# Separate key and value stores in the projection's table writer, and a new tail for the last window in `store_all` and `out_rows`

A Trainium2 kernel in raw Bass, reviewed for correctness before it was run.

## The reference

~~~python
import numpy as np
import jax
import jax.numpy as jnp
def _softmax(x, axis=-1):
    return jax.nn.softmax(x, axis=axis)
def _gelu(x):
    return jax.nn.gelu(x, approximate=True)
def _silu(x):
    return jax.nn.silu(x)
def _sigmoid(x):
    return jax.nn.sigmoid(x)
def _layernorm(x, axis=-1, eps=1e-05):
    m = jnp.mean(x, axis=axis, keepdims=True)
    v = jnp.var(x, axis=axis, keepdims=True)
    return (x - m) / jnp.sqrt(v + eps)
def _scatter_add(tgt, idx, src, axis=0):
    return tgt.at[idx].add(src)
def _segment_sum(src, seg, n):
    return jax.ops.segment_sum(src, seg, n)
kernel_name = 'mk_gnn_resnorm_d2_gnn_r16_554ca6'
def setup_inputs(seed: int=0):
    np.random.seed(seed)
    _w = jnp.asarray
    def _rec_inputs():
        import jax
        import jax.numpy as jnp
        _gk = jax.random.key(seed)
        x = -0.0003713 + 1 * jax.random.normal(jax.random.fold_in(_gk, 1), (6250, 256), jnp.float32)
        src = jax.random.randint(jax.random.fold_in(_gk, 2), (100000,), 0, 6250, jnp.int32)
        dst = jnp.minimum((6250 * jax.random.uniform(jax.random.fold_in(_gk, 3), (100000,)) ** 2.0).astype(jnp.int32), 99999)
        _o = jnp.argsort(dst, stable=True)
        src = src[_o]
        dst = dst[_o]
        edge_type_3 = jax.random.randint(jax.random.fold_in(_gk, 12), (100000,), 0, 3, jnp.int32)
        node_type_4 = jax.random.randint(jax.random.fold_in(_gk, 13), (6250,), 0, 4, jnp.int32)
        return (x, src, dst, edge_type_3, node_type_4)
    x, src, dst, edge_type_3, node_type_4 = _rec_inputs()
    def _L0_gnn_setup():
        import jax, jax.numpy as jnp
        import numpy as np
        N_NODES = 3125
        key = jax.random.key(seed)
        k1, k2, k3 = jax.random.split(key, 3)
        x = jax.random.normal(k1, (N_NODES, 256), dtype=jnp.float32)
        W = jax.random.normal(k2, (256, 256), dtype=jnp.float32) * (1.0 / np.sqrt(256))
        edge_index = jax.random.randint(k3, (2, 100000), 0, N_NODES, dtype=jnp.int64)
        return {'x': x, 'W': W, 'edge_index': edge_index}
    _L0_gnn_all = _L0_gnn_setup()
    _L0_gnn_in = {k: v for k, v in _L0_gnn_all.items() if k in ('W',)}
    del _L0_gnn_all
    def _L1_gnn_setup():
        import jax, jax.numpy as jnp
        import numpy as np
        import math
        L, H, HD, D = (3, 8, 32, 256)
        TN, TE = (4, 3)
        def _layer_norm(x, g, b, eps=1e-05):
            m = jnp.mean(x, axis=-1, keepdims=True)
            v = jnp.var(x, axis=-1, keepdims=True)
            return (x - m) / jnp.sqrt(v + eps) * g + b
        def _typed_transform(xh, W, types):
            out = jnp.zeros_like(xh)
            for t in range(W.shape[0]):
                y = jnp.einsum('mhd,hde->mhe', xh, W[t])
                out = jnp.where((types == t)[:, None, None], y, out)
            return out
        N, E = (1250, 20000)
        key = jax.random.key(seed)
        ks = jax.random.split(key, 16)
        inp = {}
        inp['x'] = jax.random.normal(ks[0], (N, D), dtype=jnp.float32)
        inp['edge_index'] = jax.random.randint(ks[1], (2, E), 0, N)
        inp['edge_type'] = jax.random.randint(ks[2], (E,), 0, TE)
        inp['node_type'] = jax.random.randint(ks[3], (N,), 0, TN)
        inp['W_Q'] = jax.random.normal(ks[4], (L, TN, H, HD, HD), dtype=jnp.float32) * 0.02
        inp['W_K'] = jax.random.normal(ks[5], (L, TN, H, HD, HD), dtype=jnp.float32) * 0.02
        inp['W_V'] = jax.random.normal(ks[6], (L, TN, H, HD, HD), dtype=jnp.float32) * 0.02
        inp['W_E'] = jax.random.normal(ks[7], (L, TE, H, HD, HD), dtype=jnp.float32) * 0.02
        inp['mu'] = jnp.ones((L, H, TE), dtype=jnp.float32)
        inp['Wo'] = jax.random.normal(ks[8], (L, D, D), dtype=jnp.float32) * 0.02
        inp['bo'] = jnp.zeros((L, D), dtype=jnp.float32)
        inp['ln1_g'] = jnp.ones((L, D), dtype=jnp.float32)
        inp['ln1_b'] = jnp.zeros((L, D), dtype=jnp.float32)
        inp['ln2_g'] = jnp.ones((L, D), dtype=jnp.float32)
        inp['ln2_b'] = jnp.zeros((L, D), dtype=jnp.float32)
        inp['w1'] = jax.random.normal(ks[9], (L, D, 4 * D), dtype=jnp.float32) * 0.02
        inp['b1'] = jnp.zeros((L, 4 * D), dtype=jnp.float32)
        inp['w2'] = jax.random.normal(ks[10], (L, 4 * D, D), dtype=jnp.float32) * 0.02
        inp['b2'] = jnp.zeros((L, D), dtype=jnp.float32)
        inp['out_g'] = jnp.ones((D,), dtype=jnp.float32)
        inp['out_b'] = jnp.zeros((D,), dtype=jnp.float32)
        return inp
    _L1_gnn_all = _L1_gnn_setup()
    _L1_gnn_in = {k: v for k, v in _L1_gnn_all.items() if k in ('W_Q', 'W_K', 'W_V', 'W_E', 'mu', 'Wo', 'bo', 'ln1_g', 'ln1_b', 'ln2_g', 'ln2_b', 'w1', 'b1', 'w2', 'b2', 'out_g', 'out_b')}
    del _L1_gnn_all
    return {'x': x, 'src': src, 'dst': dst, 'edge_type_3': edge_type_3, 'node_type_4': node_type_4, 'L0_gnn_W': _L0_gnn_in['W'], 'L1_gnn_W_Q': _L1_gnn_in['W_Q'], 'L1_gnn_W_K': _L1_gnn_in['W_K'], 'L1_gnn_W_V': _L1_gnn_in['W_V'], 'L1_gnn_W_E': _L1_gnn_in['W_E'], 'L1_gnn_mu': _L1_gnn_in['mu'], 'L1_gnn_Wo': _L1_gnn_in['Wo'], 'L1_gnn_bo': _L1_gnn_in['bo'], 'L1_gnn_ln1_g': _L1_gnn_in['ln1_g'], 'L1_gnn_ln1_b': _L1_gnn_in['ln1_b'], 'L1_gnn_ln2_g': _L1_gnn_in['ln2_g'], 'L1_gnn_ln2_b': _L1_gnn_in['ln2_b'], 'L1_gnn_w1': _L1_gnn_in['w1'], 'L1_gnn_b1': _L1_gnn_in['b1'], 'L1_gnn_w2': _L1_gnn_in['w2'], 'L1_gnn_b2': _L1_gnn_in['b2'], 'L1_gnn_out_g': _L1_gnn_in['out_g'], 'L1_gnn_out_b': _L1_gnn_in['out_b']}
def reference(x, src, dst, edge_type_3, node_type_4, L0_gnn_W, L1_gnn_W_Q, L1_gnn_W_K, L1_gnn_W_V, L1_gnn_W_E, L1_gnn_mu, L1_gnn_Wo, L1_gnn_bo, L1_gnn_ln1_g, L1_gnn_ln1_b, L1_gnn_ln2_g, L1_gnn_ln2_b, L1_gnn_w1, L1_gnn_b1, L1_gnn_w2, L1_gnn_b2, L1_gnn_out_g, L1_gnn_out_b):
    import jax
    import jax.numpy as jnp
    def _L0_gnn_ref(x, W, edge_index):
        import jax, jax.numpy as jnp
        import numpy as np
        N_NODES = 3125
        N = x.shape[0]
        src, dst = (edge_index[0], edge_index[1])
        h = x @ W
        deg = jax.ops.segment_sum(jnp.ones_like(dst, dtype=h.dtype), dst, num_segments=N)
        deg_inv_sqrt = jnp.where(deg > 0, jax.lax.rsqrt(jnp.maximum(deg, 1)), 0.0)
        norm = deg_inv_sqrt[src] * deg_inv_sqrt[dst]
        msgs = h[src] * norm[:, None]
        out = jax.ops.segment_sum(msgs, dst, num_segments=N)
        return out
    def _L1_gnn_ref(x, edge_index, edge_type, node_type, W_Q, W_K, W_V, W_E, mu, Wo, bo, ln1_g, ln1_b, ln2_g, ln2_b, w1, b1, w2, b2, out_g, out_b):
        import jax, jax.numpy as jnp
        import numpy as np
        import math
        L, H, HD, D = (3, 8, 32, 256)
        TN, TE = (4, 3)
        def _layer_norm(x, g, b, eps=1e-05):
            m = jnp.mean(x, axis=-1, keepdims=True)
            v = jnp.var(x, axis=-1, keepdims=True)
            return (x - m) / jnp.sqrt(v + eps) * g + b
        def _typed_transform(xh, W, types):
            out = jnp.zeros_like(xh)
            for t in range(W.shape[0]):
                y = jnp.einsum('mhd,hde->mhe', xh, W[t])
                out = jnp.where((types == t)[:, None, None], y, out)
            return out
        N = x.shape[0]
        src, dst = (edge_index[0], edge_index[1])
        scale = math.sqrt(HD)
        for l in range(L):
            xh = x.reshape(N, H, HD)
            Q = _typed_transform(xh, W_Q[l], node_type)
            K = _typed_transform(xh, W_K[l], node_type)
            V = _typed_transform(xh, W_V[l], node_type)
            q_dst = Q[dst]
            kt = _typed_transform(K[src], W_E[l], edge_type)
            scores = jnp.sum(q_dst * kt, axis=-1) / scale
            scores = scores * mu[l].T[edge_type]
            m = jax.ops.segment_max(scores, dst, num_segments=N)
            m = jnp.maximum(m, -1000000000.0)
            e = jnp.exp(scores - m[dst])
            s = jax.ops.segment_sum(e, dst, num_segments=N)
            w = e / (s[dst] + 1e-10)
            agg = jax.ops.segment_sum(V[src] * w[..., None], dst, num_segments=N)
            attn = agg.reshape(N, D) @ Wo[l] + bo[l]
            x = _layer_norm(x + attn, ln1_g[l], ln1_b[l])
            h = jax.nn.gelu(x @ w1[l] + b1[l], approximate=False) @ w2[l] + b2[l]
            x = _layer_norm(x + h, ln2_g[l], ln2_b[l])
        return _layer_norm(x, out_g, out_b)
    edge_index = jnp.stack([src, dst])
    x = _layernorm(x + _L0_gnn_ref(x, L0_gnn_W, edge_index), axis=-1)
    x = _layernorm(x + _L1_gnn_ref(x, edge_index, edge_type_3, node_type_4, L1_gnn_W_Q, L1_gnn_W_K, L1_gnn_W_V, L1_gnn_W_E, L1_gnn_mu, L1_gnn_Wo, L1_gnn_bo, L1_gnn_ln1_g, L1_gnn_ln1_b, L1_gnn_ln2_g, L1_gnn_ln2_b, L1_gnn_w1, L1_gnn_b1, L1_gnn_w2, L1_gnn_b2, L1_gnn_out_g, L1_gnn_out_b), axis=-1)
    return x
_drawn_inputs = setup_inputs
def setup_inputs(seed=0):
    import zlib
    import numpy as np
    out = dict(_drawn_inputs(seed))
    spreads = {'L1_gnn_mu': (1.0, 0.6),
     'L1_gnn_bo': (0.0, 0.1),
     'L1_gnn_ln1_g': (1.0, 0.2),
     'L1_gnn_ln1_b': (0.0, 0.1),
     'L1_gnn_ln2_g': (1.0, 0.2),
     'L1_gnn_ln2_b': (0.0, 0.1),
     'L1_gnn_b1': (0.0, 0.1),
     'L1_gnn_b2': (0.0, 0.1),
     'L1_gnn_out_g': (1.0, 0.2),
     'L1_gnn_out_b': (0.0, 0.1)}
    factors = {'L1_gnn_W_Q': 8.0,
     'L1_gnn_W_K': 8.0,
     'L1_gnn_W_V': 5.497,
     'L1_gnn_W_E': 8.0,
     'L1_gnn_Wo': 5.616}
    for name, (base, spread) in spreads.items():
        noise = np.random.default_rng([zlib.crc32(name.encode()), seed]).standard_normal(out[name].shape)
        drawn = base * np.exp(spread * noise) if base else spread * noise
        out[name] = jnp.asarray(drawn.astype(out[name].dtype))
    for name, factor in factors.items():
        out[name] = (out[name] * factor).astype(out[name].dtype)
    return out
~~~

## The kernel before

This version passed the check below.

Parts that the change does not touch are left out, as marked.

~~~python
import concourse.bass as bass
from concourse import mybir
from contextlib import ExitStack
import math
F32 = mybir.dt.float32
I32 = mybir.dt.int32
BF16 = mybir.dt.bfloat16
U8 = mybir.dt.uint8
ALU = mybir.AluOpType
ACT = mybir.ActivationFunctionType
AX = mybir.AxisListType
PE_ENGINE = mybir.EngineType.PE
DVE_ENGINE = mybir.EngineType.DVE
ACT_ENGINE = mybir.EngineType.Activation
P = 128
N, E, D = 6250, 100000, 256
LAYERS, HEADS, HD = 3, 8, 32
NODE_TYPES, EDGE_TYPES = 4, 3
HIDDEN = 4 * D
WINDOWS = 50
FILLED = -(-N // P)
NPAD = WINDOWS * P
TYPE_STEP = 8192
NOWHERE = 8191
TILES = 16
DUOS = TILES // 2
NT = 832
BLOCKS = NT // TILES
PAIRS = NT // 2
RING = 16
TURNS = PAIRS // RING
ROUNDS = BLOCKS // 2
TRIO = [k % 3 for k in range(RING - 1)] + [1]
TRIO_BACK = [next(d for d in range(1, RING) if TRIO[k - d] == TRIO[k]) for k in range(RING)]
TURN_BANKS, IOTA_BANK = 2, 2
assert E // P + WINDOWS <= NT and N <= TYPE_STEP and NPAD < NOWHERE and NT % (2 * TILES) == 0 and TURNS % 2 == 0 and ROUNDS == TURNS
CHUNKS = -(-(NT + 1) // P)
GROUP = 2 * P
BIG = 3.0e38
FLOOR = -1.0e9
EPS = 1e-5
SOFT_EPS = 1e-10
UHEAD = HD + 1
UROW = HEADS * UHEAD
SLOT = D + UROW
ROWS = WINDOWS + 2
FIRST_ROW, ZERO_ROW, UNREAD_ROW = ROWS, ROWS + 2, ROWS + 3
SUM_BANK, SUM_BANKS = 4, 4
RESET = 8
MARKS = CHUNKS * P // TILES
LOT = 8
LOT_DUOS = LOT // 2
WORDS = 3 * LOT
LOTS = 2 * 55
GCN_WORDS = 2 * LOT
GCN_LOTS = 2 * 54
PROJ = 2 + EDGE_TYPES
REC_PEN, REC_FIRST, REC_LAST, REC_CROSS = 0, 129, 257, 385
CROSS = 2 * TILES + 1
REC_CARRY = REC_CROSS + 2 * CROSS
REC = REC_CARRY + 1
# ... lines 62 to 75 left out
IN_RANGE = "windows are clamped to 0..WINDOWS-1 where the words are computed"
# ... lines 77 to 80 left out
SUM_TOP = (SUM_BANK + SUM_BANKS - 1) * 512
ROW_TOP = UNREAD_ROW * UROW
EVAC_TOPS = [SUM_TOP] * LOT + [ROW_TOP] * LOT
PE_TOPS = [ROW_TOP] * LOT + [SUM_TOP] * 2 * LOT
RSQRT_SIGNALS = 11
SEED = 0x5F3759DF
# ... lines 87 to 100 left out
def constants(nc, g):
    with ExitStack() as ctx:
        diff = ctx.enter_context(nc.sbuf_tensor("diff", [P, P], I32))
        type_rows = ctx.enter_context(nc.sbuf_tensor("type_rows", [WINDOWS, P], I32))
        type_rows_f = ctx.enter_context(nc.sbuf_tensor("type_rows_f", [WINDOWS, P], F32))
        type_col = ctx.enter_context(nc.sbuf_tensor("type_col", [P, WINDOWS], F32))
        made = ctx.enter_context(nc.semaphore("const_made"))
        masks = ctx.enter_context(nc.semaphore("const_masks"))
        cleared = ctx.enter_context(nc.semaphore("const_cleared"))
        loaded = ctx.enter_context(nc.semaphore("const_loaded"))
        turned = ctx.enter_context(nc.semaphore("const_turned"))
# ... lines 112 to 161 left out
def index_tiles(nc, g):
    with ExitStack() as ctx:
        def sb(name, shape, dt=F32):
            return ctx.enter_context(nc.sbuf_tensor(name, shape, dt))
        def sem(name):
            s = ctx.enter_context(nc.semaphore(name))
# ... lines 168 to 171 left out
        CHUNK = 5
        SHIFTS = (64, 32, 16, 8, 4, 2, 1)
        HIGH, LOW, QUARTERS = 32, 4, 4
        SETS = (range(0, 4), range(4, CHUNKS))
        raw = sb("ix_raw", [P, 3, CHUNKS, P], I32)
        MARK_WORDS = 9 * MARKS
# ... lines 178 to 241 left out
        LOADS = [(w0, min(w0 + 2 * CHUNK, N // P)) for w0 in range(0, N // P, 2 * CHUNK)]
# ... lines 243 to 247 left out
        FIRST, SECOND, EARLY, MIDDLE, BY_ACT = 6, 14, 32, 41, 25
        TURNED_BANKS = {0: (1, 6), 1: (1, 6), 2: (4, 5)}
        MIXED_BANKS = {0: (7, 3), 1: (7, 0), 2: (1, 6)}
# ... lines 251 to 259 left out
        K_COL, END_AT, DEG_AT = slice(0, 1), slice(64, 64 + WINDOWS), slice(128, 128 + WINDOWS)
        SET_BANK, TURN_BANK = (4, 0), (4, 5)
# ... lines 262 to 283 left out
        with nc.Block(no_gpsimd_drain=True) as block:
# ... lines 285 to 407 left out
            def _(act):
# ... lines 409 to 468 left out
                out_x(FILLED - 1, g.dis[:, FILLED - 1:FILLED])
                act.wait_ge(x_out, FILLED)
                act.nop().then_inc(scaled_too, 1)
            @block.vector
            def _(v):
# ... lines 474 to 505 left out
                END, START, COUNT, TILED, TEND, TST, OFF = range(7)
# ... lines 507 to 518 left out
                PAST, WIN, AT, BASE, WIN_P, BEYOND, WIN_NEXT, LIVE = range(8)
# ... lines 520 to 589 left out
                DEG, SAFE, ROOT, HALF = 7, 8, 9, 10
# ... lines 591 to 608 left out
                OWN, NEXT, LAST = range(3)
# ... lines 610 to 631 left out
                START_W, END_W, GOES_ON, MORE_THAN, WAS_FIRST, FIRST_OF, FIRST_BEFORE, TO_FIRST, TO_NEXT = range(9)
# ... lines 633 to 689 left out
AHEAD = 10
# ... lines 691 to 700 left out
GCN_EVAC = 3
BRING = 4
GCN_BATCHES = (7, 7, 7, 7, 7, 14)
GCN_IN_PASS = 3
X_LOT = 7
EARLY_LOTS = 5
assert sum(GCN_BATCHES) == FILLED and FILLED % X_LOT == 0
GCN_STARTS = [sum(GCN_BATCHES[:k]) for k in range(len(GCN_BATCHES) + 1)]
GCN_LISTS = [range(a, b) for a, b in zip(GCN_STARTS, GCN_STARTS[1:])]
READY_BY = E // P + 1
FIRST_PREPARED = (READY_BY + 8) // 2
TURN_HALVES, MIX_HALVES, SCALE_HALVES = (397, 400), (403, 405), (405, 407)
COPY_HALVES = (399, 402)
FIRST_NORMED = FIRST_PREPARED + GCN_BATCHES[0] + 2
GCN_NORMED = PAIRS + 2 - FIRST_NORMED
PEELED = 2
assert RING * (TURNS - PEELED) <= min(FIRST_PREPARED, TURN_HALVES[0]) and FIRST_PREPARED + GCN_STARTS[GCN_IN_PASS] == PAIRS
assert GCN_STARTS[2] <= GCN_NORMED < GCN_STARTS[3]
def gcn_edges(nc, g, gn):
    with ExitStack() as ctx:
        def sb(name, shape, dt=F32):
            return ctx.enter_context(nc.sbuf_tensor(name, shape, dt))
        def sem(name):
            s = ctx.enter_context(nc.semaphore(name))
# ... lines 725 to 748 left out
        CROSS_BANK, LAG_COPY = 3, 2
        AT_ENDS, AT_CROSS, AT_RECORD = 5, 8, 11
        flat = g.ps[:].rearrange("p b c -> p (b c)")
        with nc.Block(no_gpsimd_drain=True) as block:
            @block.sync
            def _(sp):
# ... lines 755 to 758 left out
                def store_hots(i, b):
# ... lines 760 to 764 left out
                    sp.dma_start(g.hot_t_d[bass.ds(blk, 1)].rearrange("b p c -> (b p) c"),
                                 hot_t8[:, b].rearrange("p u e -> p (u e)")).then_inc(hot_t8_stored[b], 16)
                def turn(i, last=False):
                    if isinstance(i, int) and i == 1:
                        gn.pj.load_weights(sp)
# ... lines 770 to 795 left out
            def _(act):
                def evacuate(n, j, words, w):
# ... lines 798 to 802 left out
                    act.copy(dest, source).then_inc(evacuated, 1)
                def turn(i, last=False):
                    for k in range(2 if last else RING):
                        n, w = RING * i + k, 2 * (k % LOT_DUOS)
# ... lines 807 to 833 left out
            def _(t):
                def clear(bank):
                    return t.matmul(bank, g.zeros_b[:, 0:P], g.zeros_b[:, 0:D], start=True, stop=True, skip_group_check=True)
                def restart(columns):
# ... lines 838 to 882 left out
            def _(v):
# ... lines 884 to 888 left out
                SIGNALS = 5
# ... lines 890 to 983 left out
JOINT_SIGNALS = 3 + RSQRT_SIGNALS
# ... lines 985 to 994 left out
def row_norms(v, y, s, first, out, done):
# ... lines 996 to 998 left out
    d.then_inc(done, 1)
def both(vector):
    return vector[:, None, :].to_broadcast([P, 2, D])
STEPS = WINDOWS // 2
# ... lines 1003 to 1019 left out
BATCH = 10
BATCHES = -(-FILLED // BATCH)
def batch_of(k):
    return range(BATCH * k, min(BATCH * (k + 1), FILLED))
def step_of(n):
    return range(2 * n, 2 * n + windows_of(n))
# ... lines 1026 to 1036 left out
SCALE_SIGNALS = 3 + RSQRT_SIGNALS
# ... lines 1038 to 1047 left out
def gcn_batch(win):
    return next(k for k, some in enumerate(GCN_LISTS) if win in some)
def gcn_prepared(n):
    return min(FILLED, GCN_STARTS[GCN_IN_PASS] + 3 + (n + 1))
def gcn_scaled(n):
    return max(end for end in GCN_STARTS[GCN_IN_PASS:] if end <= max(gcn_prepared(n), GCN_STARTS[GCN_IN_PASS]))
class GcnRows:
    def __init__(self, nc, g, ctx):
        def sb(name, shape, dt=F32):
            return ctx.enter_context(nc.sbuf_tensor(name, shape, dt))
        def sem(name):
            s = ctx.enter_context(nc.semaphore(name))
            self.sems.append(s)
            return s
        def stage(name, shape):
# ... lines 1063 to 1067 left out
            axes = " ".join(f"a{k}" for k in range(len(shape) - 1))
            sizes = {f"a{k}": many for k, many in enumerate(shape[2:], 1)}
            return flat.rearrange(f"p ({axes}) -> p {axes}", **sizes)
        self.sems = []
        self.late = {"pj_xm": 0, "pj_xmt": 2 * HEADS * P, "pj_k": 4 * HEADS * P, "pj_v": 4 * HEADS * P + 2 * EDGE_TYPES * D}
        self.g = g
        self.y = sb("gn_y", [P, EARLY_LOTS * X_LOT, D])
        self.m = MomentTiles(sb, "gn", max(GCN_BATCHES))
        self.x_in = [sem(f"gn_x_in{k}") for k in range(FILLED // X_LOT)]
        self.y_cleared, self.added, self.vec, self.scales_ready, self.normed, self.stored = (
            sem("gn_cleared"), sem("gn_added"), sem("gn_vec"), sem("gn_scales_ready"), sem("gn_normed"), sem("gn_stored"))
# ... lines 1079 to 1091 left out
    def load(self, sp, k):
# ... lines 1093 to 1095 left out
        if X_LOT * (k + 1) > whole:
            sp.wait_ge(self.y_cleared, 1)
            sp.dma_start(self.row(whole)[0:N - whole * P], self.g.x[whole * P:N, :]).then_inc(self.x_in[k], 16)
    def store(self, eng, k):
        some = GCN_LISTS[k]
        eng.wait_ge(self.normed, some[-1] + 1)
        eng.dma_start(windows_in(self.g.x_d, some), self.those(some)).then_inc(self.stored, 16)
    def normalize(self, act, win):
# ... lines 1104 to 1107 left out
        act.activation(self.row(win), self.row(win), ACT.Identity, bias=self.m.shift[:, k % 2, at_scale:at_scale + 1],
                       scale=self.m.rstd[:, k % 2, at_scale:at_scale + 1]).then_inc(self.normed, 1)
    def prepare(self, v, win, apart=False):
        g, y, k = self.g, self.row(win), gcn_batch(win)
        if win % X_LOT == 0:
            v.wait_ge(self.x_in[win // X_LOT], 16 * (2 if win + X_LOT == FILLED else 1))
        sums = g.sums[:, UROW * (win + 1):UROW * (win + 1) + D]
        v.scalar_tensor_tensor(out=y, in0=sums, scalar=g.dis[:, win:win + 1], in1=y,
                               op0=ALU.mult, op1=ALU.add).then_inc(self.added, 1)
        if win not in GCN_STARTS:
            self.statistics(v, win - 1, apart)
        if win == GCN_LISTS[k][-1]:
            self.statistics(v, win, apart)
    def statistics(self, v, win, apart=False):
        m, k = self.m, gcn_batch(win)
        v.wait_ge(self.added, win + 1)
# ... lines 1124 to 1156 left out
SEEN = 6
SCALE_PARTS = 4
def gcn_nodes(nc, g, gn):
    pj, normed, added = gn.pj, gn.normed, gn.added
    with nc.sbuf_tensor("gn_y_late", [P, FILLED - EARLY_LOTS * X_LOT, D], F32) as gn.y_late,             nc.Block(no_gpsimd_drain=True) as block:
        @block.sync
        def _(sp):
            for k in range(EARLY_LOTS, FILLED // X_LOT):
                gn.load(sp, k)
            pj.store_all(sp)
# ... lines 1167 to 1172 left out
        def _(act):
            done = GCN_NORMED
            act.wait_ge(pj.ones_set, 1)
            for n in range(FILLED):
                pj.copy(act, n, n % 2)
                if n >= 1:
                    act.wait_ge(added, min(n + 1, FILLED))
                    pj.out(act, (n - 1) // 2, (n - 1) % 2)
                for win in range(done, min(done + 2, gcn_scaled(n - SEEN))):
                    gn.normalize(act, win)
                    done = win + 1
                    if win + 1 in GCN_STARTS:
                        gn.store(act, gcn_batch(win))
                assert done >= min(n + 4, FILLED)
            pj.out(act, pj.TURNS - 1, 0)
        @block.gpsimd
        def _(pool):
# ... lines 1190 to 1198 left out
            for i in range(first_late, pj.TURNS - 1):
                for b in range(2):
                    pool.wait_ge(normed, 2 * i + b + 1)
                    pj.mask(pool, i, b)
            pool.wait_ge(normed, FILLED)
            pj.mask(pool, pj.TURNS - 1, 0)
        @block.vector
        def _(v):
            v.memset(gn.row(N // P), 0.0).then_inc(gn.y_cleared, 1)
            done, parts, left = GCN_STARTS[GCN_IN_PASS], None, 0
            for n in range(-1, FILLED):
                if n >= 0:
                    pj.keys(v, n)
# ... lines 1212 to 1223 left out
WEIGHTS_TURNED, WEIGHTS_MIXED = 8, 10
class Projection:
    TURNS = WINDOWS // 2
    BANK_HEADS = (range(0, 3), range(3, 6), range(6, 8))
    WIDTH = PROJ * HD
    def __init__(self, nc, g, layer, stage_sb, sem, weight_bank, q_with_v=False, ready=1):
        def sb(name, shape):
            return stage_sb(name + ("_next" if weight_bank == 3 else ""), shape)
        self.nc, self.g, self.layer, self.weight_bank, self.q_with_v, self.ready = nc, g, layer, weight_bank, q_with_v, ready
        self.wk = sb("pj_wk", [P, HEADS, HD])
        self.wkt = sb("pj_wkt", [HD, HEADS, P])
        self.we = sb("pj_we", [HD, EDGE_TYPES, HEADS, HD])
        self.mu = sb("pj_mu", [P, HEADS, EDGE_TYPES])
        self.w = sb("pj_w", [P, HEADS, PROJ, HD])
        self.xm = sb("pj_xm", [P, 2, HEADS, NODE_TYPES, HD])
        self.xmt = sb("pj_xmt", [P, 2, HEADS, P])
        self.ks = sb("pj_k", [P, 2, EDGE_TYPES, HEADS, HD])
        self.vs = sb("pj_v", [P, 2, HEADS, UHEAD])
        self.k_in, self.w_in, self.kt_turned, self.kt_copied, self.w_mixed, self.mu_scaled, self.w_ready = (
            sem("pj_k_in"), sem("pj_w_in"), sem("pj_kt_turned"), sem("pj_kt_copied"), sem("pj_w_mixed"),
            sem("pj_mu_scaled"), sem("pj_w_ready"))
        self.stored = [sem(f"pj_stored{b}") for b in range(2)]
        self.ones_set = sem("pj_ones_set")
        self.masked, self.turned, self.copied, self.mixed, self.out_v, self.out_k = (
            sem("pj_masked"), sem("pj_turned"), sem("pj_copied"), sem("pj_mixed"), sem("pj_out_v"), sem("pj_out_k"))
    def bank(self, b, k):
        return self.g.ps[:, 2 + 3 * b + k, 0:len(self.BANK_HEADS[k]) * self.WIDTH].rearrange("p (h o e) -> p h o e", o=PROJ, e=HD)
    def load_weights(self, sp):
        g, of = self.g, bass.ds(self.layer, 1)
        for t in range(NODE_TYPES):
            sp.dma_start(self.wk[t * HD:(t + 1) * HD, :, :], g.w_k[of, t].rearrange("a h d e -> (a d) h e")).then_inc(self.k_in, 16)
        sp.dma_start(self.we[:], g.w_e[of].rearrange("a t h m e -> (a m) t h e")).then_inc(self.k_in, 16)
        sp.dma_start(self.mu[:].rearrange("p h t -> p (h t)"),
                     g.mu[of].rearrange("a h t -> a (h t)").to_broadcast([P, HEADS * EDGE_TYPES])).then_inc(self.k_in, 16)
        for t in range(NODE_TYPES):
            rows = slice(t * HD, (t + 1) * HD)
            for dram, dest in ((g.w_q, self.w[rows, :, 0, :]), (g.w_v, self.w[rows, :, 1, :])):
                sp.dma_start(dest, dram[of, t].rearrange("a h d e -> (a d) h e")).then_inc(self.w_in, 16)
    def store_all(self, sp):
        g = self.g
        def store(i, both=True):
            for b in range(2 if both else 1):
                n = 2 * i + b
                sp.wait_ge(self.out_k, n + 1)
                rows = g.tab_d[:, bass.ds(P * n, P), :].rearrange("t p c -> p t c")
                sp.dma_start(rows[:, :, 0:D], self.ks[:, b].rearrange("p t h e -> p t (h e)")).then_inc(self.stored[b], 16)
                sp.dma_start(rows[:, :, D:SLOT],
                             self.vs[:, b].rearrange("p h e -> p (h e)")[:, None, :]
                             .to_broadcast([P, EDGE_TYPES, UROW])).then_inc(self.stored[b], 16)
        store(0)
        with sp.Fori(1, self.TURNS - 1) as i:
            store(i)
        store(self.TURNS - 1, both=False)
        for b in range(2):
            sp.wait_ge(self.stored[b], 32 * (self.TURNS - b))
    def turn_weights(self, t):
        t.wait_ge(self.k_in, 16 * (NODE_TYPES + 2))
        for h in range(HEADS):
            tr = t.transpose(self.g.ps[0:HD, self.weight_bank + h // 4, (h % 4) * P:(h % 4 + 1) * P], self.wk[:, h, :], self.g.ident[:])
        tr.then_inc(self.kt_turned, 1)
    def mix_weights(self, t):
        t.wait_ge(self.kt_copied, 1)
        for h in range(HEADS):
            mm = t.matmul(self.g.ps[:, self.weight_bank + h // 4, (h % 4) * EDGE_TYPES * HD:(h % 4 + 1) * EDGE_TYPES * HD],
                          self.wkt[:, h, :], self.we[:, :, h, :], start=True, stop=True)
        mm.then_inc(self.w_mixed, 1)
    def turn_half(self, t, bank, half):
        t.wait_ge(self.k_in, 16 * (NODE_TYPES + 2))
        need(t, self.kt_copied, half)
        for k in range(4):
            tr = t.transpose(self.g.ps[0:HD, bank, k * P:(k + 1) * P], self.wk[:, 4 * half + k, :], self.g.ident[:])
        tr.then_inc(self.kt_turned, 1)
    def copy_half(self, act, bank, half):
        act.wait_ge(self.kt_turned, half + 1)
        act.copy(self.wkt[:, 4 * half:4 * half + 4, :].rearrange("p h n -> p (h n)"),
                 self.g.ps[0:HD, bank, :]).then_inc(self.kt_copied, 1)
    def mix_half(self, t, bank, half):
        t.wait_ge(self.kt_copied, 2)
        need(t, self.w_ready, half)
        for k in range(4):
            mm = t.matmul(self.g.ps[:, bank, k * EDGE_TYPES * HD:(k + 1) * EDGE_TYPES * HD],
                          self.wkt[:, 4 * half + k, :], self.we[:, :, 4 * half + k, :], start=True, stop=True)
        mm.then_inc(self.w_mixed, 1)
    def scale_half(self, v, bank, half):
        if half == 0:
            v.tensor_scalar(self.mu[:], self.mu[:], float(HD) ** -0.5, None, ALU.mult).then_inc(self.mu_scaled, 1)
            v.wait_ge(self.mu_scaled, 1)
        v.wait_ge(self.w_mixed, half + 1)
        v.tensor_tensor(self.w[:, 4 * half:4 * half + 4, 2:PROJ, :],
                        self.g.ps[:, bank, 0:4 * EDGE_TYPES * HD].rearrange("p (h t e) -> p h t e", h=4, t=EDGE_TYPES),
                        self.mu[:, 4 * half:4 * half + 4, :, None].to_broadcast([P, 4, EDGE_TYPES, HD]),
                        ALU.mult).then_inc(self.w_ready, 1)
    def turn(self, t, n, b):
# ... lines 1317 to 1322 left out
    def mix(self, t, n, b):
        t.wait_ge(self.copied, n + 1)
        need(t, self.out_v, 3 * (n - 1))
        need(t, self.out_k, n - 1)
        for k, heads in enumerate(self.BANK_HEADS):
            for h in heads:
                mm = t.matmul(self.bank(b, k)[:, h - heads[0]], self.xmt[:, b, h, :], self.w[:, h], start=True, stop=True)
        mm.then_inc(self.mixed, 1)
    def multiply_first(self, t):
        self.turn(t, 0, 0)
# ... lines 1333 to 1336 left out
    def multiply(self, t):
        with t.Fori(1, self.TURNS - 1) as i:
# ... lines 1339 to 1341 left out
            self.mix(t, 2 * i, 0)
        self.turn(t, FILLED - 1, 0)
        self.mix(t, FILLED - 2, 1)
        self.mix(t, FILLED - 1, 0)
    def copy_weights(self, act):
        act.wait_ge(self.kt_turned, 1)
        act.copy(self.wkt[:].rearrange("p (b h) n -> p b (h n)", b=2),
                 self.g.ps[0:HD, self.weight_bank:self.weight_bank + 2, :]).then_inc(self.kt_copied, 1)
    def copy(self, act, n, b):
        act.wait_ge(self.turned, n + 1)
        need(act, self.mixed, n - 1)
        act.copy(self.xmt[:, b].rearrange("p (k h) n -> p k (h n)", k=2), self.g.ps[:, 0:2, :]).then_inc(self.copied, 1)
    def out(self, act, i, b):
        n = 2 * i + b
        act.wait_ge(self.mixed, n + 1)
        need(act, self.stored[b], 32 * i)
        for k, heads in enumerate(self.BANK_HEADS):
            if self.q_with_v:
                act.copy(self.q_row(n, heads), self.bank(b, k)[:, :, 0, :])
            act.copy(self.vs[:, b, heads[0]:heads[-1] + 1, 0:HD], self.bank(b, k)[:, :, 1, :]).then_inc(self.out_v, 1)
    def copy_last(self, act):
        self.copy(act, FILLED - 1, 0)
        self.out(act, self.TURNS - 2, 1)
        self.out(act, self.TURNS - 1, 0)
    def set_ones(self, pool):
        self.nc.gpsimd.memset(self.vs[:, :, :, HD:UHEAD], 1.0).then_inc(self.ones_set, 1)
    def mask(self, pool, i, b):
        n = 2 * i + b
# ... lines 1370 to 1374 left out
                                     types, ALU.mult).then_inc(self.masked, 1)
    def scale_weights(self, v):
        v.wait_ge(self.k_in, 16 * (NODE_TYPES + 2))
        v.tensor_scalar(self.mu[:], self.mu[:], float(HD) ** -0.5, None, ALU.mult).then_inc(self.mu_scaled, 1)
        v.wait_ge(self.w_mixed, 1)
        v.wait_ge(self.mu_scaled, 1)
        for half in range(2):
            shape = [P, 4, EDGE_TYPES, HD]
            d = v.tensor_tensor(self.w[:, 4 * half:4 * half + 4, 2:PROJ, :],
                                self.g.ps[:, self.weight_bank + half, 0:4 * EDGE_TYPES * HD].rearrange("p (h t e) -> p h t e", h=4, t=EDGE_TYPES),
                                self.mu[:, 4 * half:4 * half + 4, :, None].to_broadcast(shape), ALU.mult)
        d.then_inc(self.w_ready, 1)
    def q_row(self, n, heads):
        row = self.g.sums[:, bass.ds(UROW * (n + 2) + heads[0] * HD, len(heads) * HD)]
        return row.rearrange("p (h e) -> p h e", e=HD)
    def keys(self, v, n):
        i, b = divmod(n, 2)
        need(v, self.stored[b], 32 * i)
        for k, heads in enumerate(self.BANK_HEADS):
            v.wait_ge(self.out_v, 3 * n + k + 1)
            d = v.tensor_copy(self.ks[:, b, :, heads[0]:heads[-1] + 1, :].rearrange("p t h e -> p h t e"),
                              self.bank(b, k)[:, :, 2:PROJ, :])
        d.then_inc(self.out_k, 1)
    def out_rows(self, v):
        def out(i, b):
            n = 2 * i + b
            need(v, self.stored[b], 32 * i)
            for k, heads in enumerate(self.BANK_HEADS):
                v.wait_ge(self.out_v, 3 * n + k + 1)
                v.tensor_copy(self.ks[:, b, :, heads[0]:heads[-1] + 1, :].rearrange("p t h e -> p h t e"),
                              self.bank(b, k)[:, :, 2:PROJ, :])
                d = v.tensor_copy(self.q_row(n, heads), self.bank(b, k)[:, :, 0, :])
            d.then_inc(self.out_k, 1)
        with v.Fori(1, self.TURNS) as i:
            out(i - 1, 0)
            out(i - 1, 1)
        out(self.TURNS - 1, 0)
LAG_Q = 1
LAG_SCORE = 2
LAG_WEIGH = 14
LAG_SUM = 16
LAG_EVAC = 33
HRING = 4
WRING = 4
SOFT_TURN, SOFT_CROSS, SOFT_OUT, SOFT_WEIGHTS = 3, 4, 5, 6
MERGE = 1
HC = HIDDEN // P
class NodeWeights:
    def __init__(self, nc, ctx, tag):
        def sb(name, shape):
            return ctx.enter_context(nc.sbuf_tensor(name + tag, shape, F32))
        self.wo = sb("nw_wo", [P, 2, D])
        self.w1 = sb("nw_w1", [P, 2, HIDDEN])
        self.w2 = sb("nw_w2", [P, HC, D])
        self.b1_row = sb("nw_b1_row", [HC, P])
        self.rows = sb("nw_rows", [P, 6, D])
        self.x1_first = sb("nw_x1_first", [P, 2, D])
        self.x1b_first = sb("nw_x1b_first", [P, 2, D])
        self.loaded = ctx.enter_context(nc.semaphore("nw_loaded"))
        (self.x_in, self.biased, self.shared, self.averaged, self.turned, self.copied, self.attended, self.vec,
         self.scaled, self.x1_ready, self.x1_biased) = self.front = [
            ctx.enter_context(nc.semaphore(f"nw_{name}")) for name in (
                "x_in", "biased", "shared", "averaged", "turned", "copied", "attended", "vec", "scaled", "x1_ready",
                "x1_biased")]
class FirstStep:
    FREED = 4
    def __init__(self, kv, first_slot):
        flat = kv[:].rearrange("p s c -> p (s c)")
        at = 2 * SLOT * first_slot
        def room(slot, start, many):
            start += at + 2 * SLOT * slot
            return flat[:, start:start + many]
        self.x, self.y, self.a, self.yg = (room(slot, start, 2 * D).rearrange("p (w c) -> p w c", w=2)
# ... lines 1448 to 1455 left out
def attention_edges(nc, g, layer, nw):
    with ExitStack() as ctx:
        def sb(name, shape, dt=F32):
            return ctx.enter_context(nc.sbuf_tensor(name + g.tag, shape, dt))
        def sem(name):
            s = ctx.enter_context(nc.semaphore(name))
            sems.append(s)
            return s
        sems = []
        kv = sb("at_kv", [P, 2 * RING, SLOT])
        prod = sb("at_prod", [P, 2, GROUP * 2])
        wv = sb("at_wv", [P, WRING, 2, UROW])
        hot = sb("at_hot", [P, HRING, 2, P])
        hot_t = sb("at_hot_t", [P, HRING, 2, P])
# ... lines 1470 to 1482 left out
        top_all = sb("at_top_all", [P, P])
        faded_sums = sb("at_faded_sums", [P, UROW])
        rec_in = [sem(f"at_rec_in{b}") for b in range(2)]
        hot_in = [sem(f"at_hot_in{b}") for b in range(2)]
# ... lines 1487 to 1496 left out
        SOFT_BANK, WEIGHT_BANK, Q_BANKS = 3, 2, 2
# ... lines 1498 to 1506 left out
        SCORES_AT, ENDS_AT, FADE_AT = 0, P, 176
# ... lines 1508 to 1510 left out
        AVERAGE_AT, TURN_AT, COPY_AT, ATTEND_AT, ADD_AT, SCALE_AT, FIRST_AT = 5, 6, 7, 8, 9, 10, 12
# ... lines 1512 to 1534 left out
        with nc.Block(no_gpsimd_drain=True) as block:
            @block.sync
            def _(sp):
# ... lines 1538 to 1547 left out
                def load_record(i, b):
                    blk = 2 * i + b
                    need_apart(sp, tops_ready, blk - 1)
                    sp.dma_start(rec[:, b, :], g.rec_d[bass.ds(blk, 1)].rearrange("b p r -> (b p) r")).then_inc(rec_in[b], 16)
                def block_of(i, b, last=False):
                    if not last:
                        load_columns(i + b, 1 - b)
# ... lines 1555 to 1560 left out
                sp.dma_start(nw.wo[:], g.wo[bass.ds(layer, 1)].rearrange("a (c k) n -> k (a c) n", c=2)).then_inc(nw.loaded, 16)
                for k, dram in enumerate((g.bo, g.ln1_g, g.ln1_b, g.b2, g.ln2_g, g.ln2_b)):
                    sp.dma_start(nw.rows[:, k, :], dram[bass.ds(layer, 1), :].to_broadcast([P, D])).then_inc(nw.loaded, 16)
                sp.dma_start(nw.b1_row[:], g.b1[bass.ds(layer, 1)].rearrange("a (c k) -> (a c) k", c=HC)).then_inc(nw.loaded, 16)
# ... lines 1565 to 1574 left out
            def _(pool):
                def fetch(k, j, index):
                    nc.gpsimd.indirect_dma_start(
                        kv[:, 2 * k + j, :], None, g.tab_d.rearrange("t n c -> (t n) c"),
                        bass.IndirectOffsetOnAxis(index, 0)).then_inc(g.landed[k], 16)
                gather_tiles(nc, pool, g.idx_kv, (weighed,), fetch)
                pool.wait_ge(nw.loaded, 16 * 10)
                pool.wait_ge(nw.x_in, 16)
                nc.gpsimd.tensor_tensor(fs.x, fs.x, both(nw.rows[:, BO]), ALU.add).then_inc(nw.biased, 1)
                pool.wait_ge(nw.x1_ready, 1)
                nc.gpsimd.tensor_tensor(nw.x1b_first[:], nw.x1_first[:], both(nw.rows[:, B2]), ALU.add).then_inc(nw.x1_biased, 1)
            @block.scalar
            def _(act):
                def evacuate(n, j, words, w, first_of_block=None):
                    source, dest = flat[:, bass.ds(words[w], UROW)], g.sums[:, bass.ds(words[LOT + w], UROW)]
                    act.lower_ap(source)
                    act.lower_ap(dest)
# ... lines 1592 to 1644 left out
            def _(t):
                def clear(bank):
                    return t.matmul(bank, g.zeros_b[:, 0:P], g.zeros_b[:], start=True, stop=True, skip_group_check=True)
                def restart(columns):
                    return t.matmul(columns, g.zeros_b[:, 0:P], g.zeros_b[:, 0:RESET], start=True, stop=True, skip_group_check=True)
                def emit(k, at, i, words):
# ... lines 1651 to 1657 left out
                    if now := at(LAG_SUM):
                        n, slot, turn = now
                        own = [flat[:, bass.ds(words[LOT + w + j], UROW)] for j in range(2)]
                        following = [flat[:, bass.ds(words[2 * LOT + w + j], RESET)] for j in range(2)]
                        for ap in own + following:
# ... lines 1663 to 1665 left out
                        for j in range(2):
                            mm = t.matmul(own[j], hot[:, slot % HRING, j, :], wv[:, slot % WRING, j, :],
                                          start=False, stop=True, skip_group_check=True)
                            if j == 1 and not at(LAG_Q):
                                mm.then_inc(stepped, 1)
# ... lines 1671 to 1683 left out
                    if blk := soft_block(i, k, SOFT_OUT):
# ... lines 1685 to 1689 left out
                        t.matmul(soft(SCORES_AT, P), top_all[:], g.minus_ident[:],
                                 start=False, stop=True).then_inc(lowered, 1)
                    if now := at(LAG_Q):
                        n, slot, turn = now
# ... lines 1694 to 1727 left out
            def _(v):
# ... lines 1729 to 1740 left out
                def add_first(b, par, to):
                    first = (FIRST_ROW + par) * UROW
                    v.wait_ge(merging, b + 1)
                    v.tensor_tensor(to, faded_sums[:], g.sums[:, first:first + UROW], ALU.add).then_inc(merged, 1)
                def emit(k, at, i):
                    score_now, weigh_now = at(LAG_SCORE), at(LAG_WEIGH)
# ... lines 1747 to 1875 left out
def attention_nodes(nc, g, layer, nw, following=None):
    with ExitStack() as ctx:
        def sb(name, shape, dt=F32):
            return ctx.enter_context(nc.sbuf_tensor(name + g.tag, shape, dt))
        def sem(name):
            s = ctx.enter_context(nc.semaphore(name))
# ... lines 1882 to 1900 left out
        JOINT = JOINT_SIGNALS + last
        peeled, after = (4, 3) if last else (2, 2)
        SECOND_AT = 5
# ... lines 1904 to 1933 left out
        if following is not None:
# ... lines 1935 to 1938 left out
            EARLY = STEPS - 3
        def in_pass(n):
            return isinstance(n, int) and n == 0
        with nc.Block(no_gpsimd_drain=True) as block:
# ... lines 1943 to 2122 left out
            def _(pool):
                pool.wait_ge(w_in, 16 * 10)
                def emit(n, b, i):
                    if in_pass(n):
                        pool.nop().then_inc(x_biased, 1)
                    elif real(n):
                        pool.wait_ge(x_in[b], 16 * i + 16 * b)
                        need(pool, vec1, CHAIN1 * (n - 2) + 1)
                        nc.gpsimd.tensor_tensor(xb[:, b], x[:, b], both(rows[:, BO]), ALU.add).then_inc(x_biased, 1)
                    if real(n - 2):
                        need(pool, normed, n - 2)
                        pool.wait_ge(vec2, CHAIN2 * (n - 1))
                        nc.gpsimd.tensor_tensor(zg[:], zn[:], both(rows[:, LN2_G]), ALU.mult).then_inc(gained, 1)
                        pool.wait_ge(gained, n - 1)
                        if last:
                            need(pool, third, n - 3)
                        else:
                            need(pool, stored[b], 16 * (i - 1))
                        nc.gpsimd.tensor_tensor(out[:, b], zg[:], both(rows[:, LN2_B]), ALU.add).then_inc(normed, 1)
                    if in_pass(n):
                        pool.nop().then_inc(x1_biased, 1)
                    elif real(n):
                        pool.wait_ge(x1_ready, n + 1)
                        nc.gpsimd.tensor_tensor(x1b[:, b], x1[:, b], both(rows[:, B2]), ALU.add).then_inc(x1_biased, 1)
                    if last and real(n - 3):
                        if isinstance(n, int) and n == 3:
                            pool.wait_ge(fin_rows_in, 32)
                        pool.wait_ge(first_in[1 - b], 16 * (i - 1 + b))
                        need(pool, summed4, n - 4)
                        nc.gpsimd.tensor_tensor(first_b[:, 1 - b], first[:, 1 - b], both(fin_rows[:, 1]), ALU.add).then_inc(first_biased, 1)
                    if pj and isinstance(n, int) and n == STEPS - 1:
                        pj.set_ones(pool)
# ... lines 2155 to 2166 left out
            def _(v):
# ... lines 2168 to 2180 left out
                def emit(n, b, i):
# ... lines 2182 to 2191 left out
                    if last and real(n - 4):
                        if isinstance(n, int) and n == 4:
                            v.wait_ge(fin_rows_in, 32)
                        v.wait_ge(third, n - 3)
                        v.tensor_tensor(zg3[:], z3[:, b], both(fin_rows[:, 0]), ALU.mult).then_inc(gained3, 1)
                        v.wait_ge(gained3, n - 3)
                        v.wait_ge(first_biased, n - 3)
# ... lines 2199 to 2246 left out
INPUTS = ["x", "src", "dst", "edge_type_3", "node_type_4", "L0_gnn_W", "L1_gnn_W_Q", "L1_gnn_W_K", "L1_gnn_W_V",
          "L1_gnn_W_E", "L1_gnn_mu", "L1_gnn_Wo", "L1_gnn_bo", "L1_gnn_ln1_g", "L1_gnn_ln1_b", "L1_gnn_ln2_g",
          "L1_gnn_ln2_b", "L1_gnn_w1", "L1_gnn_b1", "L1_gnn_w2", "L1_gnn_b2", "L1_gnn_out_g", "L1_gnn_out_b"]
def gnn_kernel(nc, ins, out):
# ... lines 2251 to 2254 left out
    def dram(name, shape, dt=F32):
        return nc.dram_tensor(name, shape, dt, kind="Internal").ap()
# ... lines 2257 to 2265 left out
    with ExitStack() as ctx:
        def sb(name, shape, dt=F32):
            return ctx.enter_context(nc.sbuf_tensor(name, shape, dt))
        g.ps = ctx.enter_context(nc.psum_tensor("ps", [P, 8, 512], F32))
# ... lines 2270 to 2283 left out
        g.landed = [ctx.enter_context(nc.semaphore(f"landed{k}")) for k in range(RING)]
        g.probed, g.listed_in = (ctx.enter_context(nc.semaphore(name)) for name in ("probed", "listed_in"))
        constants(nc, g)
        with nc.sbuf_tensor("before", [P, BLOCKS], F32) as g.before, \
                nc.sbuf_tensor("minus_iota", [P, P], F32) as g.minus_iota, \
                nc.sbuf_tensor("minus_place", [P, CHUNKS * P], F32) as g.minus_place, \
                nc.sbuf_tensor("gcn_words", [P, GCN_LOTS * GCN_WORDS], I32) as g.gcn_tab, \
                nc.sbuf_tensor("idx_x", [P, NT], I32) as g.idx_x, \
                nc.sbuf_tensor("gc_rows", [P, RING * 2 * D], F32) as g.gcn_rows:
# ... lines 2293 to 2308 left out
def kernel(**inputs):
# ... lines 2310 to 2315 left out
    for name in INPUTS:
        a = _np.ascontiguousarray(inputs[name])
        arrays[f"in_{name}"] = a
        args.append(nc.dram_tensor(f"in_{name}", a.shape, _mybir.dt.from_np(a.dtype), kind="ExternalInput").ap())
    out = nc.dram_tensor("out_0", (N, D), _mybir.dt.float32, kind="ExternalOutput").ap()
# ... lines 2321 to 2324 left out
~~~

## The change

The table rows of a window have a key part, which VectorE evacuates from PSUM, and a value part, which ScalarE evacuates. The change gives each part its own wait, on the engine that produced its data. For the last window the values go out first. VectorE starts on the keys as soon as the matmuls are done, signals the key store, and only then copies the query rows, which shortens the tail of the projection.

~~~diff
--- before.py
+++ after.py
@@ -1260,21 +1260,27 @@
             for dram, dest in ((g.w_q, self.w[rows, :, 0, :]), (g.w_v, self.w[rows, :, 1, :])):
                 sp.dma_start(dest, dram[of, t].rearrange("a h d e -> (a d) h e")).then_inc(self.w_in, 16)
     def store_all(self, sp):
         g = self.g
-        def store(i, both=True):
-            for b in range(2 if both else 1):
-                n = 2 * i + b
-                sp.wait_ge(self.out_k, n + 1)
-                rows = g.tab_d[:, bass.ds(P * n, P), :].rearrange("t p c -> p t c")
-                sp.dma_start(rows[:, :, 0:D], self.ks[:, b].rearrange("p t h e -> p t (h e)")).then_inc(self.stored[b], 16)
-                sp.dma_start(rows[:, :, D:SLOT],
-                             self.vs[:, b].rearrange("p h e -> p (h e)")[:, None, :]
-                             .to_broadcast([P, EDGE_TYPES, UROW])).then_inc(self.stored[b], 16)
+        def store_keys(n, b):
+            sp.wait_ge(self.out_k, n + 1)
+            rows = g.tab_d[:, bass.ds(P * n, P), :].rearrange("t p c -> p t c")
+            sp.dma_start(rows[:, :, 0:D], self.ks[:, b].rearrange("p t h e -> p t (h e)")).then_inc(self.stored[b], 16)
+        def store_values(n, b):
+            sp.wait_ge(self.out_v, 3 * n + 3)
+            rows = g.tab_d[:, bass.ds(P * n, P), :].rearrange("t p c -> p t c")
+            sp.dma_start(rows[:, :, D:SLOT],
+                         self.vs[:, b].rearrange("p h e -> p (h e)")[:, None, :]
+                         .to_broadcast([P, EDGE_TYPES, UROW])).then_inc(self.stored[b], 16)
+        def store(i):
+            for b in range(2):
+                store_keys(2 * i + b, b)
+                store_values(2 * i + b, b)
         store(0)
         with sp.Fori(1, self.TURNS - 1) as i:
             store(i)
-        store(self.TURNS - 1, both=False)
+        store_values(FILLED - 1, 0)
+        store_keys(FILLED - 1, 0)
         for b in range(2):
             sp.wait_ge(self.stored[b], 32 * (self.TURNS - b))
     def turn_weights(self, t):
         t.wait_ge(self.k_in, 16 * (NODE_TYPES + 2))
@@ -1407,9 +1413,17 @@
             d.then_inc(self.out_k, 1)
         with v.Fori(1, self.TURNS) as i:
             out(i - 1, 0)
             out(i - 1, 1)
-        out(self.TURNS - 1, 0)
+        last = FILLED - 1
+        v.wait_ge(self.mixed, FILLED)
+        need(v, self.stored[0], 32 * (self.TURNS - 1))
+        for k, heads in enumerate(self.BANK_HEADS):
+            d = v.tensor_copy(self.ks[:, 0, :, heads[0]:heads[-1] + 1, :].rearrange("p t h e -> p h t e"),
+                              self.bank(0, k)[:, :, 2:PROJ, :])
+        d.then_inc(self.out_k, 1)
+        for k, heads in enumerate(self.BANK_HEADS):
+            v.tensor_copy(self.q_row(last, heads), self.bank(0, k)[:, :, 0, :])
 LAG_Q = 1
 LAG_SCORE = 2
 LAG_WEIGH = 14
 LAG_SUM = 16
~~~

## The check

The check is the build for the chip, then a run in the instruction-level simulator with its race detector on. The run must end, and the outputs must be finite and agree with the reference within bounds. The ways it can end:

A. it passes
B. a data race: two accesses to the same memory (SBUF, PSUM or DRAM) that nothing orders, a PSUM bank conflict among them
C. a semaphore race: a wait that different increments can meet, or an increment or clear that is not ordered with a wait and can change what the wait sees
D. deadlock or hang: instructions wait on each other for ever, whether the build finds the cycle, the simulator stops, or the run times out
E. NaN or inf turns up in an output or on the way
F. wrong values: finite, but they differ from the reference by more than the check allows
G. a read of memory that was never written or still holds another tile's data, or an access out of bounds
H. the build refuses the kernel: no space, an operand or instruction that the hardware rules do not allow, or a check of the builder such as low-precision accumulation
I. the chip stops the program with an error

## The review, before the run

**Counts.** N = 6250 gives FILLED = 49, and TURNS = 25. The peeled store, `Fori(1, 24)` and the tail cover windows 0..48. Each window issues two DMAs of 16 on `stored[b]`, so the totals are 32·25 for b = 0 and 32·24 for b = 1. These match `32 * (self.TURNS - b)`.

`out_v` rises by 3 per window and ends at 147, which is what `store_values(48, 0)` waits for. `out_k` ends at 49 and `mixed` at 49. All three match their waits.

**Deadlock.** `mix(48)` needs `copied` 49, `out_v` 141 and `out_k` 47, all produced by windows up to 46 and by the last copy. ScalarE's last `out` needs `mixed` 49 and `stored[0]` 768. VectorE's tail needs the same two. The stores of window 46 depend on nothing later. No cycle.

**Semaphore `stored[0]`.** The value store of window 48 can now be issued before VectorE has passed `need(v, self.stored[0], 32 * (self.TURNS - 1))`. It waits for `out_v` 147, and ScalarE produces that only after its own wait for 768. The semaphore has therefore already reached 768 through the older stores, and the extra 16 cannot meet VectorE's wait falsely. ScalarE's own wait for 768, before it can raise `out_v` to 147, is what keeps this sound.

**SBUF.** `vs[:, 0]` is written by ScalarE and read after `out_v` 147. The column of ones was already needed by the earlier windows' stores. `ks[:, 0]` is rewritten after 768, and its last copy carries `out_k`; the earlier copies on VectorE finish before it, as the old code also assumed. The last `q_row` copies carry no increment. Their readers belong to the next phase, so they rest on the end-of-block drain and barrier. `no_gpsimd_drain=True` leaves the other engines' drain in place, but the block code is not shown.

**PSUM data.** VectorE reads what PE wrote after `mixed` 49, which orders write before read directly. No later matmul reuses banks 2..4 within this projection.

**PSUM banks: least trust.** In the loop, VectorE touches bank k of a window only after `v.wait_ge(self.out_v, 3 * n + k + 1)`. ScalarE has then finished `act.copy(self.vs..., self.bank(b, k)[:, :, 1, :])` on that bank. The wait is per bank although `mixed` alone would make the data valid, so its purpose is to keep the two engines out of one bank.

The new tail replaces it with `v.wait_ge(self.mixed, FILLED)`. ScalarE's `out(self.TURNS - 1, 0)` waits for the same `mixed` 49 and the same `stored[0]` 768, then reads banks 2, 3, 4 in that order. VectorE reads banks 2, 3, 4 in that order too, on all 128 partitions. Nothing orders the two: neither waits for the other, and `out_v` is no longer consulted by VectorE here.

The columns differ (output 1 against outputs 2..4) and both accesses are reads, but the Trainium skill's "PSUM — Partial Sum Buffer" page counts two engines reading one bank and quadrant at once as a collision, with wrong data on the chip.

Timing does not separate them. The last mix is eight fp32 matmuls of 160 columns each. ScalarE's three copies of window 47 and VectorE's six can be done around the time it ends. Both engines can then leave the same wait and open bank 2 together. ScalarE's read takes about (172+96)/1.2 ≈ 220 ns and VectorE's about (120+288)/0.96 ≈ 425 ns, so they would overlap. A detector working from ordering alone needs no overlap.

The one escape is a checker that ignores read against read in a bank. The per-bank handshake in the old code argues against that.

**Shapes and numerics.** The slices, `bank(0, k)` and the `q_row` offsets are those of the old `out`. Values are unchanged. The rows at 48·P..49·P lie inside the table.

Chances: A 0.27, B 0.63, C 0.04, D 0.01, E 0.01, F 0.02, G 0.01, H 0.01, I 0.00.

Forecast: B

## The result

The version failed with a data race.

~~~text
PsumBankConflict: PSUM bank conflict (core 0): Activation READ(ps) and the earlier DVE READ(ps) both use PSUM bank 2, partitions 0-31, and nothing orders them: the earlier instruction is DVE instruction #4941 and engine Activation is only synchronized with DVE instructions through #4931. Two engines may not access one 2048-byte PSUM bank within the same 32-partition quadrant at the same time, reads included and whether or not their bytes overlap (here partitions 0-127 on DVE and 0-127 on Activation): the bank is one single-ported RAM per partition and the hardware does not arbitrate. On trn2 the NEFF runs to completion and NRT reports TRAINIUM_NC_ERROR_TYPE_PSUM_COLLISION (NRT_EXEC_COMPLETED_WITH_ERR, code 1004), a colliding read can return corrupted data and a colliding Activation or DVE write is mostly dropped; measured for every pairing of a PE write, an Activation read or write and a DVE read or write in one block, clean across quadrants and across banks. Order the two with a semaphore wait, or put them on different banks. (neuron-cc's scheduler fences such pairs, in a pass concourse does not run; Tile serializes the accesses to each PSUM bank.)
Prior Instruction I-23542 : DVE TensorCopy out=[dt.float32@sums_set+13200:[[14784, 128], [1, 96]]] in=[dt.float32@ps_set+1024:[[4096, 128], [160, 3], [1, 32]]] 
Current Instruction I-22738 : ACT TensorCopy wait:S[pj_stored0]>=768 out=[dt.float32@pj_v_next_set:[[528, 128], [33, 3], [1, 32]]] in=[dt.float32@ps_set+1056:[[4096, 128], [160, 3], [1, 32]]]  update:S[pj_out_v]++1
~~~

## The repair

A later version passed the same check. Against the failing version:

~~~diff
--- before.py
+++ after.py
@@ -1409,21 +1409,21 @@
                 v.wait_ge(self.out_v, 3 * n + k + 1)
                 v.tensor_copy(self.ks[:, b, :, heads[0]:heads[-1] + 1, :].rearrange("p t h e -> p h t e"),
                               self.bank(b, k)[:, :, 2:PROJ, :])
                 d = v.tensor_copy(self.q_row(n, heads), self.bank(b, k)[:, :, 0, :])
             d.then_inc(self.out_k, 1)
         with v.Fori(1, self.TURNS) as i:
             out(i - 1, 0)
             out(i - 1, 1)
         last = FILLED - 1
-        v.wait_ge(self.mixed, FILLED)
         need(v, self.stored[0], 32 * (self.TURNS - 1))
         for k, heads in enumerate(self.BANK_HEADS):
+            v.wait_ge(self.out_v, 3 * last + k + 1)
             d = v.tensor_copy(self.ks[:, 0, :, heads[0]:heads[-1] + 1, :].rearrange("p t h e -> p h t e"),
                               self.bank(0, k)[:, :, 2:PROJ, :])
         d.then_inc(self.out_k, 1)
         for k, heads in enumerate(self.BANK_HEADS):
             v.tensor_copy(self.q_row(last, heads), self.bank(0, k)[:, :, 0, :])
 LAG_Q = 1
 LAG_SCORE = 2
 LAG_WEIGH = 14
 LAG_SUM = 16
~~~

## Why

**The fault.** For the last window, `out_rows` opens its tail with `v.wait_ge(self.mixed, FILLED)`. This orders VectorE behind TensorE, which wrote the banks. It does not order VectorE against ScalarE, which reads the same banks.

ScalarE's `out(self.TURNS - 1, 0)` waits for `mixed` 49 and for `stored[0]` at 32·24 = 768. VectorE's tail waits for the same two values. ScalarE then copies output 1 of banks 2, 3 and 4, while VectorE copies outputs 2..4 and afterwards output 0 of those banks. The old `out` had `v.wait_ge(self.out_v, 3 * n + k + 1)` before each bank. That wait put VectorE behind ScalarE's copy of the bank, and the tail lost it.

**The message, decoded.**
- A bank holds 512 fp32, so `ps_set+1024` is the start of bank 2. The pattern `[160, 3], [1, 32]` takes output 0 of three heads.
- UROW is 8·33 = 264, and `sums_set+13200` is 264·50. `q_row` uses row n + 2, so n is 48. The prior instruction is the last window's query copy for the first three heads.
- `ps_set+1056` is output 1 in the same bank. With `S[pj_stored0]>=768` and the `pj_out_v` update, this is ScalarE's first value copy for window 48.

**The instruction numbers.** ScalarE was synchronized with VectorE through #4931. `mix` of window 48 needs `out_k` at 47, which is the last copy of window 46. If only copies are numbered, window 47 takes six, the tail's keys take three, and the first query copy is #4941. The numbering rule is not shown, but the count agrees.

**The repair.** The added `v.wait_ge(self.out_v, 3 * last + k + 1)` asks for 145, 146 and 147, one before each bank. ScalarE raises `out_v` when each copy completes, so each key copy follows ScalarE's read of its bank. The query copies come after the third wait and are ordered for all three banks. This is a real ordering, so it cures the conflict.

Dropping the wait on `mixed` plays no part in the cure. ScalarE takes that wait before it can raise `out_v`, so `out_v` already implies it.

The split into `store_keys` and `store_values`, the values-first order at the end, and keys before queries all remain in the passing version. They were not the cause.

**Not settled.** The run stopped at the first pair. The key copies, and banks 3 and 4, lacked the same order by the code, but no message names them. The report does not say whether the two reads overlapped in time.

## On a chip

Yes, whenever the two reads overlap: the Trainium skill's page "PSUM — Partial Sum Buffer" reports a ScalarE read against a VectorE read in one bank and quadrant as a measured collision, with error 1004 and mostly wrong data for the readers. The code gives both engines the same two waits, so an overlap is possible, but no run shown measures whether it happens.

## The review in hindsight

The review was right, and the deciding step was comparing the waits of the two readers: "Nothing orders the two: neither waits for the other, and `out_v` is no longer consulted by VectorE here." It also asked what the old per-bank wait was for, given that `mixed` alone makes the data valid, and answered that it kept the two engines out of one bank.

One detail was incomplete. The review followed VectorE through banks 2, 3 and 4 once, with the key copies, and said both engines could "open bank 2 together". VectorE goes through those banks a second time for the query rows, and the reported pair is the first of these copies against ScalarE's first value copy. The review looked at the tail's `q_row` copies for who reads their output in `sums` and for their offsets, not for the bank they share with ScalarE. Its timing estimate was not needed, since the message turns on missing order.

It left open that a checker might ignore two reads in a bank. The message closes that with "reads included".

## What to carry to other kernels

When a change replaces a wait on another reader with a wait on the producer, check what else the old wait ordered. In PSUM, two engines that only read one bank and quadrant still need an order between them, even on different columns. If both start from the same producer's semaphore, that wait does not keep them apart. Follow every pass an engine makes over the bank, including later copies moved behind the first loop.
